# First query contraction step computed in plain fp32 straight from the staging ring, with the accumulation start flags and ring-reuse waits adapted to it

A Trainium2 kernel in raw Bass, reviewed for correctness before it was run.

## The reference

~~~python
import numpy as np
import jax
import jax.numpy as jnp
def _softmax(x, axis=-1):
    return jax.nn.softmax(x, axis=axis)
def _gelu(x):
    return jax.nn.gelu(x, approximate=True)
def _silu(x):
    return jax.nn.silu(x)
def _sigmoid(x):
    return jax.nn.sigmoid(x)
def _layernorm(x, axis=-1, eps=1e-05):
    m = jnp.mean(x, axis=axis, keepdims=True)
    v = jnp.var(x, axis=axis, keepdims=True)
    return (x - m) / jnp.sqrt(v + eps)
def _scatter_add(tgt, idx, src, axis=0):
    return tgt.at[idx].add(src)
def _segment_sum(src, seg, n):
    return jax.ops.segment_sum(src, seg, n)
kernel_name = 'mk_xattn_seq_d1_seqx_r4_473709'
def setup_inputs(seed: int=0):
    np.random.seed(seed)
    _w = jnp.asarray
    def _rec_inputs():
        import jax
        import jax.numpy as jnp
        _rk = jax.random.key(seed)
        x = -0.000125 + 0.9999 * jax.random.normal(jax.random.fold_in(_rk, 1), (2, 512, 512), jnp.float32)
        _lenS = 512 - jax.random.randint(jax.random.fold_in(_rk, 7), (2,), 0, max(1, 512 // 4) + 1, jnp.int32)
        _lenS2 = 1024 - jax.random.randint(jax.random.fold_in(_rk, 8), (2,), 0, max(1, 1024 // 4) + 1, jnp.int32)
        _ctx_1024P = jax.random.normal(jax.random.fold_in(_rk, 11), (2, 16, 256), jnp.float32)
        _ctx_1024c = jax.random.dirichlet(jax.random.fold_in(_rk, 511), 0.3 * jnp.ones((16,), jnp.float32), (2, 1024))
        _ctx_1024t = jnp.einsum('bsk,bkd->bsd', _ctx_1024c, _ctx_1024P)
        _ctx_1024t = _ctx_1024t * jax.lax.rsqrt(jnp.mean(jnp.square(_ctx_1024t)) + 1e-12) * 0.953939
        ctx_1024 = 4.13588e-05 + 0.999923 * (_ctx_1024t + 0.3 * jax.random.normal(jax.random.fold_in(_rk, 611), (2, 1024, 256), jnp.float32))
        return (x, ctx_1024)
    x, ctx_1024 = _rec_inputs()
    def _L0_xattn_setup():
        import jax, jax.numpy as jnp
        import numpy as np
        EPS = 1e-06
        def _rmsnorm(x, w):
            var = jnp.mean(jnp.square(x), axis=-1, keepdims=True)
            return x * jax.lax.rsqrt(var + EPS) * w
        key = jax.random.key(seed)
        ks = jax.random.split(key, 6)
        B, N, M = (4, 1024, 512)
        d_model, memory_dim = (512, 256)
        hidden_states = jax.random.normal(ks[0], (B, N, d_model), dtype=jnp.float32)
        memory = jax.random.normal(ks[1], (B, M, memory_dim), dtype=jnp.float32)
        W_mem = jax.random.normal(ks[2], (d_model, memory_dim), dtype=jnp.float32) / np.sqrt(memory_dim)
        W_gate = jax.random.normal(ks[3], (d_model, 2 * d_model), dtype=jnp.float32) / np.sqrt(2 * d_model)
        b_gate = jax.random.normal(ks[4], (d_model,), dtype=jnp.float32) * 0.01
        norm_w = jnp.ones((d_model,), dtype=jnp.float32)
        return {'hidden_states': hidden_states, 'memory': memory, 'W_mem': W_mem, 'W_gate': W_gate, 'b_gate': b_gate, 'norm_w': norm_w}
    _L0_xattn_all = _L0_xattn_setup()
    _L0_xattn_in = {k: v for k, v in _L0_xattn_all.items() if k in ('W_mem', 'W_gate', 'b_gate', 'norm_w')}
    del _L0_xattn_all
    return {'x': x, 'ctx_1024': ctx_1024, 'L0_xattn_W_mem': _L0_xattn_in['W_mem'], 'L0_xattn_W_gate': _L0_xattn_in['W_gate'], 'L0_xattn_b_gate': _L0_xattn_in['b_gate'], 'L0_xattn_norm_w': _L0_xattn_in['norm_w']}
def reference(x, ctx_1024, L0_xattn_W_mem, L0_xattn_W_gate, L0_xattn_b_gate, L0_xattn_norm_w):
    import jax
    import jax.numpy as jnp
    def _L0_xattn_ref(hidden_states, memory, W_mem, W_gate, b_gate, norm_w):
        import jax, jax.numpy as jnp
        import numpy as np
        EPS = 1e-06
        def _rmsnorm(x, w):
            var = jnp.mean(jnp.square(x), axis=-1, keepdims=True)
            return x * jax.lax.rsqrt(var + EPS) * w
        D = hidden_states.shape[-1]
        memory_proj = jnp.einsum('bme,de->bmd', memory, W_mem)
        scores = jnp.einsum('bnd,bmd->bnm', hidden_states, memory_proj) / jnp.sqrt(jnp.float32(D))
        attn = jax.nn.softmax(scores, axis=-1)
        memory_context = jnp.einsum('bnm,bmd->bnd', attn, memory_proj)
        gate_input = jnp.concatenate([hidden_states, memory_context], axis=-1)
        gate = jax.nn.sigmoid(jnp.einsum('bnf,df->bnd', gate_input, W_gate) + b_gate)
        fused = hidden_states + gate * memory_context
        return _rmsnorm(fused, norm_w)
    x = _L0_xattn_ref(x, ctx_1024, L0_xattn_W_mem, L0_xattn_W_gate, L0_xattn_b_gate, L0_xattn_norm_w)
    return x
_drawn_inputs = setup_inputs
def setup_inputs(seed=0):
    import zlib
    import numpy as np
    out = dict(_drawn_inputs(seed))
    spreads = {'L0_xattn_norm_w': (1.0, 0.2)}
    factors = {'L0_xattn_b_gate': 53.777}
    for name, (base, spread) in spreads.items():
        noise = np.random.default_rng([zlib.crc32(name.encode()), seed]).standard_normal(out[name].shape)
        drawn = base * np.exp(spread * noise) if base else spread * noise
        out[name] = jnp.asarray(drawn.astype(out[name].dtype))
    for name, factor in factors.items():
        out[name] = (out[name] * factor).astype(out[name].dtype)
    return out
~~~

## The kernel before

This version passed the check below.

~~~python
import concourse.bass as bass
from concourse import mybir
from contextlib import ExitStack
def xattn_kernel(nc, xT, ctxT, ctxN, w_mem, w_memT, w_gateT, x_rows, b_gate, norm_w, out):
    f32 = mybir.dt.float32
    f32r = mybir.dt.float32r
    ALU = mybir.AluOpType
    ACT = mybir.ActivationFunctionType
    AXIS = mybir.AxisListType
    P = 128
    B, _, KD, N = xT.shape
    KE, M = ctxT.shape[2:]
    KM = M // P
    D, E = KD * P, KE * P
    T = N // P
    BANK = 512
    SCALE = float(D) ** -0.5
    EPS = 1e-6
    RING = 10
    WARM = 35
    PAIRS = 3
    PROBS = 3
    assert N == BANK and D == BANK and M == 2 * BANK and KE == 2 and T == 4
    ctx = ExitStack()
    with ctx:
        def sb(name, shape, dt=f32):
            return ctx.enter_context(nc.sbuf_tensor(name, shape, dt))
        def pair(name, shape):
            return sb(name + "_hi", shape, f32r), sb(name + "_lo", shape, f32r)
        def sem(name):
            return ctx.enter_context(nc.semaphore(name))
        xT_s = pair("xT", [P, B, KD, N])
        ctxT_s = pair("ctxT", [P, KE, M])
        ctxN_s = pair("ctxN", [P, KM, E])
        wm_s = pair("wm", [P, KE, KD, P])
        wmT_s = pair("wmT", [P, KE, D])
        wgT_s = pair("wgT", [P, 2 * KD, D])
        qT_s = pair("qT", [P, KE, N])
        pT_s = pair("pT", [P, KM, N])
        aT_s = [w[:, KD:KD + KE] for w in wgT_s]
        wcT_s = [w[:].rearrange("p c k n -> p c (k n)") for w in wm_s]
        ring = sb("ring", [P, RING, BANK])
        QUAD = 32
        NQ = P // QUAD
        squares_of = [ring[:, 2 * n:2 * n + 2].rearrange("p a n -> p (a n)") for n in range(2)]
        placed = [ring[:, 2 * n:2 * n + 2].rearrange("p a n -> p (a n)") for n in range(2, 4)]
        passage = [nc.dram_tensor(f"passage{t}", [P, M], f32).ap() for t in range(T)]
        probs = sb("probs", [P, PROBS, M])
        ident = sb("ident", [P, P])
        warm = sb("warm", [P, P], mybir.dt.bfloat16)
        one = sb("one", [P, 1])
        table = sb("table", [P, 1])
        bias = sb("bias", [P, D])
        gain = sb("gain", [P, D])
        xr = sb("xr", [P, 2, D])
        gate = sb("gate", [P, 2, 1 + D])
        squares = sb("squares", [P, 1 + D])
        res = sb("res", [P, 2, D])
        neg_max = sb("neg_max", [P, B * T])
        row_sum = sb("row_sum", [P, B * T])
        inv_sum = sb("inv_sum", [P, B * T])
        mean_sq = sb("mean_sq", [P, B * T])
        left_sq = sb("left_sq", [P, 1])
        rstd = sb("rstd", [P, B * T])
        neg_half = sb("neg_half", [P, 1])
        wide = ctx.enter_context(nc.psum_tensor("wide", [P, PAIRS, 2, BANK], f32))
        acc = ctx.enter_context(nc.psum_tensor("acc", [P, 2, BANK], f32))
        blocks = []
        index_of = {}
        def block(key, src, operand, *place):
            hi, lo = (o[(slice(None), *place)] for o in operand)
            index_of[key] = len(blocks)
            blocks.append((src, hi, lo, key))
        def wm_block(c, half):
            ks = slice(half * KD // 2, (half + 1) * KD // 2)
            block(("wm", c, half), w_mem[:, c, ks], wm_s, c, ks)
        def xT_block(b, k):
            block(("xT", b, k), xT[b, :, k], xT_s, b, k)
        def ctxT_block(b, c, h):
            cols = slice(h * BANK, (h + 1) * BANK)
            block(("ctxT", b, c, h), ctxT[b, :, c, cols], ctxT_s, c, cols)
        def ctxN_block(b, j):
            rows = slice(2 * j, 2 * j + 2)
            block(("ctxN", b, j), ctxN[b, :, rows], ctxN_s, rows)
        def wgT_block(k):
            block(("wgT", k), w_gateT[:, k], wgT_s, k)
        wm_block(0, 0)
        xT_block(0, 0)
        wm_block(1, 0)
        xT_block(0, 1)
        wm_block(0, 1)
        xT_block(0, 2)
        wm_block(1, 1)
        xT_block(0, 3)
        for c in range(KE):
            for h in range(2):
                ctxT_block(0, c, h)
        for k in range(KD):
            xT_block(1, k)
        for k in range(KD, 2 * KD):
            wgT_block(k)
        for j in range(KM // 2):
            ctxN_block(0, j)
        for h in range(2):
            for c in range(KE):
                ctxT_block(1, c, h)
        for k in range(KD):
            wgT_block(k)
        for c in range(KE):
            block(("wmT", c), w_memT[:, c], wmT_s, c)
        for j in range(KM // 2):
            ctxN_block(1, j)
        NB = len(blocks)
        LAST = B * T - 1
        HALVES = (slice(0, D // 2), slice(D // 2, D))
        def slot(i):
            hi = blocks[i][1]
            if len(hi.shape) == 2:
                return ring[:, i % RING, 0:hi.shape[1]]
            a, c = hi.shape[1:]
            return ring[:, i % RING, 0:a * c].rearrange("p (a c) -> p a c", a=a)
        FIRST_ON_POOL = 28
        BY_ACT = (index_of["xT", 0, 0], index_of["xT", 0, 1])
        dve_lo = list(range(FIRST_ON_POOL))
        pool_lo = list(range(FIRST_ON_POOL, NB))
        loaded = [sem(f"loaded{i}") for i in range(NB)]
        vec_loaded = sem("vec_loaded")
        x_loaded = [sem(f"x_loaded{i}") for i in range(2)]
        stored = [sem(f"stored{i}") for i in range(2)]
        warm_set, one_set, neg_half_set = sem("warm_set"), sem("one_set"), sem("neg_half_set")
        eps_set = sem("eps_set")
        ones_set, ident_set = sem("ones_set"), sem("ident_set")
        act_ready = sem("act_ready")
        hi_act, lo_dve, lo_pool = sem("hi_act"), sem("lo_dve"), sem("lo_pool")
        q_sum, scores_sum, wc_sum, a_sum = sem("q_sum"), sem("scores_sum"), sem("wc_sum"), sem("a_sum")
        ga_sum, mc_sum = sem("ga_sum"), sem("mc_sum")
        ga_half, mc_half = sem("ga_half"), sem("mc_half")
        arg_half, tanh_half = sem("arg_half"), sem("tanh_half")
        turned, squared_up = sem("turned"), sem("squared_up")
        sent = [sem(f"sent{n}") for n in range(2)]
        landed = [sem(f"landed{n}") for n in range(2)]
        q_hi, q_lo = sem("q_hi"), sem("q_lo")
        maxed, exped, summed = sem("maxed"), sem("exped"), sem("summed")
        inv_done, normed = sem("inv_done"), sem("normed")
        pT_hi, pT_lo = sem("pT_hi"), sem("pT_lo")
        wc_hi, wc_lo = sem("wc_hi"), sem("wc_lo")
        a_hi, a_lo = sem("a_hi"), sem("a_lo")
        arg_done, tanh_done = sem("arg_done"), sem("tanh_done")
        gated, fused = sem("gated"), sem("fused")
        gated_half, fused_half = sem("gated_half"), sem("fused_half")
        squared, left_squared = sem("squared"), sem("left_squared")
        rstd_done, res_done = sem("rstd_done"), sem("res_done")
        last_gained, last_left, last_right = sem("last_gained"), sem("last_left"), sem("last_right")
        stored_left, stored_right = sem("stored_left"), sem("stored_right")
        def nth_tile(b, t):
            return T * b + t + 1
        def nth_chunk(b, c):
            return KE * b + c + 1
        uses = [("scores", 0), ("scores", 1), ("scores", 2), ("turn", 0), ("scores", 3), ("turn", 1),
                ("turn", 2), ("wc", 0), ("turn", 3)]
        uses += [("scores", 4), ("scores", 5), ("gate", 0), ("scores", 6), ("gate", 1), ("scores", 7)]
        uses += [("gate", j) for j in range(2, B * T)]
        def banks(kind, j):
            return uses.index((kind, j)) % PAIRS
        def wait_banks(eng, kind, j):
            n = uses.index((kind, j)) - PAIRS
            if n < 0:
                return
            kind, i = uses[n]
            if kind == "scores":
                eng.wait_ge(exped, i + 1)
            elif kind == "turn":
                eng.wait_ge(pT_lo, i + 1)
            elif kind == "wc":
                eng.wait_ge(wc_lo, KE)
            else:
                eng.wait_ge(gated, i + 1)
        def wait_hi(eng, i):
            eng.wait_ge(hi_act, i + 1)
        def wait_lo(eng, i):
            if i < FIRST_ON_POOL:
                eng.wait_ge(lo_dve, dve_lo.index(i) + 1)
            else:
                eng.wait_ge(lo_pool, pool_lo.index(i) + 1)
        def wait_place(eng, key):
            if key[0:2] == ("ctxT", 1):
                eng.wait_ge(scores_sum, T)
            if key[0:2] == ("ctxN", 1):
                eng.wait_ge(a_sum, nth_chunk(0, KE - 1))
        def by_quarter(operand, t):
            rows = operand[:, :, t * P:(t + 1) * P]
            return rows.rearrange("p k (q n) -> p q k n", q=NQ)
        def from_quarters(t):
            return placed[t % 2].rearrange("p (q k n) -> p q k n", q=NQ, k=KM)
        block_ctx = ctx.enter_context(nc.Block())
        @block_ctx.sync
        def _(sp):
            def load_x(j):
                sp.dma_start(xr[:, j % 2], x_rows[j]).then_inc(x_loaded[j % 2], 16)
            for i, (src, _, _, key) in enumerate(blocks):
                if i in BY_ACT:
                    continue
                if i >= RING:
                    wait_hi(sp, i - RING)
                    wait_lo(sp, i - RING)
                sp.dma_start(slot(i), src).then_inc(loaded[i], 16)
                if key == ("ctxT", 1, KE - 1, 1):
                    sp.dma_start(bias[:], b_gate.partition_broadcast(P)).then_inc(vec_loaded, 16)
                    sp.dma_start(gain[:], norm_w.partition_broadcast(P)).then_inc(vec_loaded, 16)
                    load_x(0)
                    load_x(1)
            def next_x(j):
                sp.wait_ge(fused, j - 1)
                load_x(j)
            def store(j):
                sp.wait_ge(res_done, j + 1)
                sp.dma_start(out[j], res[:, j % 2]).then_inc(stored[j % 2], 16)
            def send(t):
                sp.wait_ge(squared_up, t + 1)
                sp.dma_start(passage[t], squares_of[t % 2]).then_inc(sent[t % 2], 16)
            def fetch(t):
                if t < 2:
                    wait_lo(sp, NB - 1)
                else:
                    sp.wait_ge(pT_lo, T + t - 1)
                sp.wait_ge(sent[t % 2], 16 * (t // 2 + 1))
                quarters = passage[t].rearrange("(q j) (r f) -> r j q f", q=NQ, r=NQ)
                for r in range(NQ):
                    sp.dma_start(placed[t % 2][r * QUAD:(r + 1) * QUAD].rearrange("j (q f) -> j q f", q=NQ),
                                 quarters[r]).then_inc(landed[t % 2], 16)
            send(0)
            fetch(0)
            send(1)
            fetch(1)
            next_x(2)
            store(0)
            send(2)
            fetch(2)
            next_x(3)
            store(1)
            send(3)
            fetch(3)
            next_x(4)
            store(2)
            for j in range(3, LAST):
                if j + 2 < B * T:
                    next_x(j + 2)
                store(j)
            sp.wait_ge(last_left, 1)
            sp.dma_start(out[LAST, :, HALVES[0]], res[:, LAST % 2, HALVES[0]]).then_inc(stored_left, 16)
            for j, done in enumerate(stored):
                sp.wait_ge(done, 16 * (B * T // 2 - j))
            sp.wait_ge(stored_left, 16)
            sp.wait_ge(stored_right, 16)
        @block_ctx.gpsimd
        def _(pool):
            nc.gpsimd.memset(neg_half[:], -0.5).then_inc(neg_half_set, 1)
            nc.gpsimd.memset(ident[:], 1.0).then_inc(ones_set, 1)
            pool.wait_ge(ones_set, 1)
            nc.gpsimd.affine_select(ident[:], ident[:], [[-1, P]], ALU.is_equal, 0.0, base=0,
                                    channel_multiplier=1).then_inc(ident_set, 1)
            def split_lo(i):
                _, hi, lo, key = blocks[i]
                wait_hi(pool, i)
                wait_place(pool, key)
                nc.gpsimd.tensor_tensor(lo, slot(i), hi.bitcast(f32), ALU.subtract).then_inc(lo_pool, 1)
            def norm_factor(j):
                pool.wait_ge(squared, j + 1)
                col = slice(j, j + 1)
                nc.gpsimd.tensor_tensor(rstd[:, col], mean_sq[:, col], neg_half[:], ALU.pow)\
                    .then_inc(rstd_done, 1)
            for i in pool_lo:
                split_lo(i)
            pool.wait_ge(neg_half_set, 1)
            for j in range(B * T):
                norm_factor(j)
        @block_ctx.scalar
        def _(act):
            for i in BY_ACT:
                nc.scalar.dma_start(slot(i), blocks[i][0]).then_inc(loaded[i], 16)
            act.wait_ge(one_set, 1)
            nc.scalar.activation(table[:], one[:], ACT.Exp).then_inc(act_ready, 1)
            def split_hi(*ids):
                for i in ids:
                    _, hi, _, key = blocks[i]
                    act.wait_ge(loaded[i], 16)
                    wait_place(act, key)
                    nc.scalar.activation(hi, slot(i), ACT.Copy).then_inc(hi_act, 1)
            def query_hi(b, c):
                act.wait_ge(q_sum, nth_chunk(b, c))
                if b:
                    act.wait_ge(scores_sum, T)
                nc.scalar.activation(qT_s[0][:, c], acc[:, c], ACT.Copy, scale=SCALE).then_inc(q_hi, 1)
            def exponentials(j):
                act.wait_ge(maxed, j + 1)
                if j - PROBS >= T:
                    act.wait_ge(squared_up, j - PROBS - T + 1)
                elif j >= PROBS:
                    act.wait_ge(turned, j - PROBS + 1)
                nc.scalar.activation(probs[:, j % PROBS].rearrange("p (h m) -> p h m", h=2),
                                     wide[:, banks("scores", j)], ACT.Exp, bias=neg_max[:, j:j + 1],
                                     accum_out=row_sum[:, j:j + 1]).then_inc(exped, 1)
            def placed_hi(t):
                act.wait_ge(landed[t % 2], 16 * NQ * (t // 2 + 1))
                if t == 0:
                    act.wait_ge(a_sum, nth_chunk(0, KE - 1))
                nc.scalar.activation(by_quarter(pT_s[0], t), from_quarters(t), ACT.Copy).then_inc(pT_hi, 1)
            def turned_hi(j):
                act.wait_ge(turned, j + 1)
                rows = slice(j % T * P, (j % T + 1) * P)
                nc.scalar.activation(pT_s[0][:, :, rows],
                                     wide[:, banks("turn", j)].rearrange("p h (k n) -> p (h k) n", n=P),
                                     ACT.Copy).then_inc(pT_hi, 1)
            def weight_hi(c):
                act.wait_ge(wc_sum, c + 1)
                nc.scalar.activation(wcT_s[0][:, c], wide[:, banks("wc", 0), c], ACT.Copy).then_inc(wc_hi, 1)
            def attended_hi(b, c):
                act.wait_ge(a_sum, nth_chunk(b, c))
                if b:
                    act.wait_ge(mc_sum, nth_tile(b - 1, T - 1))
                nc.scalar.activation(aT_s[0][:, c], acc[:, c], ACT.Copy).then_inc(a_hi, 1)
            def gate_tanh(j):
                act.wait_ge(arg_done, j + 1)
                nc.scalar.activation(gate[:, j % 2, 1:], gate[:, j % 2, 1:], ACT.Tanh, scale=0.5)\
                    .then_inc(tanh_done, 1)
            def mean_square(j):
                act.wait_ge(fused, j + 1)
                if j == 0:
                    act.wait_ge(eps_set, 1)
                nc.scalar.activation(squares[:], gate[:, j % 2], ACT.Square, scale=SCALE,
                                     accum_out=mean_sq[:, j:j + 1]).then_inc(squared, 1)
            split_hi(0, 1, 2, 3, 4, 5, 6, 7, 8, 9)
            query_hi(0, 0)
            split_hi(10)
            query_hi(0, 1)
            split_hi(11, 12, 13)
            exponentials(0)
            split_hi(14, 15)
            exponentials(1)
            split_hi(16)
            exponentials(2)
            turned_hi(0)
            split_hi(17, 18)
            turned_hi(1)
            exponentials(3)
            query_hi(1, 0)
            split_hi(19)
            query_hi(1, 1)
            turned_hi(2)
            split_hi(20, 21)
            weight_hi(0)
            turned_hi(3)
            split_hi(22, 23)
            weight_hi(1)
            split_hi(*range(24, 34))
            attended_hi(0, 0)
            attended_hi(0, 1)
            split_hi(*range(34, NB))
            exponentials(4)
            exponentials(5)
            gate_tanh(0)
            placed_hi(0)
            mean_square(0)
            exponentials(6)
            gate_tanh(1)
            placed_hi(1)
            mean_square(1)
            exponentials(7)
            gate_tanh(2)
            mean_square(2)
            placed_hi(2)
            gate_tanh(3)
            placed_hi(3)
            mean_square(3)
            for c in range(KE):
                attended_hi(1, c)
            for j in range(T, LAST):
                gate_tanh(j)
                mean_square(j)
            for h, cols in enumerate(HALVES):
                half = gate[:, LAST % 2, 1:][:, cols]
                act.wait_ge(arg_half, h + 1)
                nc.scalar.activation(half, half, ACT.Tanh, scale=0.5).then_inc(tanh_half, 1)
            act.wait_ge(squared, LAST)
            act.wait_ge(fused_half, 1)
            left = slice(0, 1 + HALVES[0].stop)
            nc.scalar.activation(squares[:, left], gate[:, LAST % 2, left], ACT.Square,
                                 scale=SCALE, accum_out=left_sq[:]).then_inc(left_squared, 1)
            right = res[:, LAST % 2, HALVES[1]]
            act.wait_ge(last_gained, 2)
            act.wait_ge(rstd_done, LAST + 1)
            nc.scalar.activation(right, right, ACT.Copy, scale=rstd[:, LAST:]).then_inc(last_right, 1)
            act.wait_ge(last_right, 1)
            nc.scalar.dma_start(out[LAST, :, HALVES[1]], right).then_inc(stored_right, 16)
        @block_ctx.vector
        def _(dve):
            nc.vector.memset(warm[:].bitcast(mybir.dt.uint32), 0).then_inc(warm_set, 1)
            nc.vector.memset(one[:], 1.0).then_inc(one_set, 1)
            nc.vector.memset(gate[:, :, 0:1], (EPS * D) ** 0.5).then_inc(eps_set, 1)
            def split_lo(*ids):
                for i in ids:
                    _, hi, lo, key = blocks[i]
                    wait_hi(dve, i)
                    wait_place(dve, key)
                    nc.vector.tensor_tensor(lo, slot(i), hi.bitcast(f32), ALU.subtract).then_inc(lo_dve, 1)
            def query_lo(b, c):
                dve.wait_ge(q_hi, nth_chunk(b, c))
                nc.vector.scalar_tensor_tensor(out=qT_s[1][:, c], in0=acc[:, c], scalar=SCALE,
                                               in1=qT_s[0][:, c].bitcast(f32), op0=ALU.mult,
                                               op1=ALU.subtract).then_inc(q_lo, 1)
            def row_max(j):
                dve.wait_ge(scores_sum, j + 1)
                nc.vector.reduce_max(neg_max[:, j:j + 1], wide[:, banks("scores", j)], AXIS.XY,
                                     negate=True).then_inc(maxed, 1)
            def normalize(j):
                dve.wait_ge(exped, j + 1)
                nc.vector.reciprocal(inv_sum[:, j:j + 1], row_sum[:, j:j + 1]).then_inc(inv_done, 1)
                dve.wait_ge(inv_done, j + 1)
                nc.vector.tensor_scalar(probs[:, j % PROBS], probs[:, j % PROBS], inv_sum[:, j:j + 1], None,
                                        ALU.mult).then_inc(normed, 1)
            def square_up(t):
                dve.wait_ge(normed, T + t + 1)
                if t < 2:
                    wait_lo(dve, NB - 7 + 2 * t)
                    wait_hi(dve, NB - 7 + 2 * t)
                else:
                    dve.wait_ge(sent[t % 2], 16 * (t // 2))
                nc.vector.transpose(squares_of[t % 2].rearrange("p (r k n) -> p k r n", r=NQ, k=KM),
                                    probs[:, (T + t) % PROBS].rearrange("p (k r n) -> p k r n", r=NQ, k=KM))\
                    .then_inc(squared_up, 1)
            def placed_lo(t):
                dve.wait_ge(pT_hi, T + t + 1)
                nc.vector.tensor_tensor(by_quarter(pT_s[1], t), from_quarters(t),
                                        by_quarter(pT_s[0], t).bitcast(f32), ALU.subtract).then_inc(pT_lo, 1)
            def turned_lo(j):
                dve.wait_ge(pT_hi, j + 1)
                rows = slice(j % T * P, (j % T + 1) * P)
                nc.vector.tensor_tensor(pT_s[1][:, :, rows],
                                        wide[:, banks("turn", j)].rearrange("p h (k n) -> p (h k) n", n=P),
                                        pT_s[0][:, :, rows].bitcast(f32), ALU.subtract).then_inc(pT_lo, 1)
            def weight_lo(c):
                dve.wait_ge(wc_hi, c + 1)
                nc.vector.tensor_tensor(wcT_s[1][:, c], wide[:, banks("wc", 0), c],
                                        wcT_s[0][:, c].bitcast(f32), ALU.subtract).then_inc(wc_lo, 1)
            def attended_lo(b, c):
                dve.wait_ge(a_hi, nth_chunk(b, c))
                nc.vector.tensor_tensor(aT_s[1][:, c], acc[:, c], aT_s[0][:, c].bitcast(f32),
                                        ALU.subtract).then_inc(a_lo, 1)
            def gate_arg(j):
                if j == 0:
                    dve.wait_ge(vec_loaded, 32)
                dve.wait_ge(ga_sum, j + 1)
                if j >= 2:
                    dve.wait_ge(squared, j - 1)
                    dve.wait_ge(res_done, j - 1)
                nc.vector.tensor_tensor(gate[:, j % 2, 1:], wide[:, banks("gate", j), 0], bias[:], ALU.add)\
                    .then_inc(arg_done, 1)
            def gated_context(j):
                dve.wait_ge(tanh_done, j + 1)
                dve.wait_ge(mc_sum, j + 1)
                nc.vector.scalar_tensor_tensor(out=gate[:, j % 2, 1:], in0=gate[:, j % 2, 1:], scalar=1.0,
                                               in1=wide[:, banks("gate", j), 1], op0=ALU.add,
                                               op1=ALU.mult).then_inc(gated, 1)
            def fuse(j):
                dve.wait_ge(gated, j + 1)
                dve.wait_ge(x_loaded[j % 2], 16 * (j // 2 + 1))
                nc.vector.scalar_tensor_tensor(out=gate[:, j % 2, 1:], in0=gate[:, j % 2, 1:],
                                               scalar=0.5, in1=xr[:, j % 2],
                                               op0=ALU.mult, op1=ALU.add).then_inc(fused, 1)
            def finish(j):
                dve.wait_ge(rstd_done, j + 1)
                if j >= 2:
                    dve.wait_ge(stored[j % 2], 16 * (j // 2))
                nc.vector.scalar_tensor_tensor(out=res[:, j % 2], in0=gate[:, j % 2, 1:],
                                               scalar=rstd[:, j:j + 1], in1=gain[:],
                                               op0=ALU.mult, op1=ALU.mult).then_inc(res_done, 1)
            def finish_last():
                n = LAST % 2
                row = gate[:, n, 1:]
                for i, cols in enumerate(HALVES):
                    dve.wait_ge(ga_half, i + 1)
                    if i == 0:
                        dve.wait_ge(squared, LAST - 1)
                        dve.wait_ge(res_done, LAST - 1)
                    nc.vector.tensor_tensor(row[:, cols], wide[:, banks("gate", LAST), i, cols],
                                            bias[:, cols], ALU.add).then_inc(arg_half, 1)
                finish(LAST - 1)
                dve.wait_ge(x_loaded[n], 16 * (LAST // 2 + 1))
                for i, cols in enumerate(HALVES):
                    dve.wait_ge(tanh_half, i + 1)
                    dve.wait_ge(mc_half, i + 1)
                    nc.vector.scalar_tensor_tensor(out=row[:, cols], in0=row[:, cols], scalar=1.0,
                                                   in1=acc[:, i, cols], op0=ALU.add,
                                                   op1=ALU.mult).then_inc(gated_half, 1)
                    dve.wait_ge(gated_half, i + 1)
                    nc.vector.scalar_tensor_tensor(out=row[:, cols], in0=row[:, cols], scalar=0.5,
                                                   in1=xr[:, n, cols], op0=ALU.mult,
                                                   op1=ALU.add).then_inc(fused_half, 1)
                dve.wait_ge(fused_half, 2)
                dve.wait_ge(left_squared, 1)
                nc.vector.tensor_tensor_reduce(squares[:, 1 + HALVES[1].start:], row[:, HALVES[1]],
                                               row[:, HALVES[1]], 1.0 / D, left_sq[:], ALU.mult, ALU.add,
                                               mean_sq[:, LAST:]).then_inc(squared, 1)
                dve.wait_ge(stored[n], 16 * (LAST // 2))
                for cols in HALVES:
                    nc.vector.tensor_tensor(res[:, n, cols], row[:, cols], gain[:, cols], ALU.mult)\
                        .then_inc(last_gained, 1)
                dve.wait_ge(last_gained, 1)
                dve.wait_ge(rstd_done, LAST + 1)
                nc.vector.tensor_scalar(res[:, n, HALVES[0]], res[:, n, HALVES[0]], rstd[:, LAST:], None,
                                        ALU.mult).then_inc(last_left, 1)
            split_lo(0, 1, 2, 3, 4, 5, 6, 7, 8, 9)
            query_lo(0, 0)
            split_lo(10)
            query_lo(0, 1)
            split_lo(11, 12)
            row_max(0)
            split_lo(13)
            row_max(1)
            normalize(0)
            split_lo(14)
            row_max(2)
            split_lo(15)
            normalize(1)
            normalize(2)
            split_lo(16)
            turned_lo(0)
            split_lo(17)
            row_max(3)
            turned_lo(1)
            split_lo(18)
            normalize(3)
            query_lo(1, 0)
            split_lo(19)
            query_lo(1, 1)
            turned_lo(2)
            split_lo(20)
            weight_lo(0)
            split_lo(21)
            turned_lo(3)
            split_lo(22, 23)
            weight_lo(1)
            split_lo(24, 25, 26, 27)
            attended_lo(0, 0)
            attended_lo(0, 1)
            row_max(4)
            normalize(4)
            row_max(5)
            square_up(0)
            normalize(5)
            gate_arg(0)
            square_up(1)
            gated_context(0)
            fuse(0)
            row_max(6)
            placed_lo(0)
            finish(0)
            normalize(6)
            gate_arg(1)
            square_up(2)
            gated_context(1)
            fuse(1)
            row_max(7)
            placed_lo(1)
            finish(1)
            normalize(7)
            gate_arg(2)
            square_up(3)
            gated_context(2)
            fuse(2)
            placed_lo(2)
            finish(2)
            gate_arg(3)
            gated_context(3)
            fuse(3)
            placed_lo(3)
            finish(3)
            for c in range(KE):
                attended_lo(1, c)
            for j in range(T, LAST):
                gate_arg(j)
                if j > T:
                    finish(j - 1)
                gated_context(j)
                fuse(j)
            finish_last()
        @block_ctx.tensor
        def _(pe):
            HI, LO = 0, 1
            def keep_warm(n):
                for _ in range(n):
                    nc.tensor.matmul(wide[:, PAIRS - 1, 1, 0:P], warm[:], warm[:], start=True, stop=True)
            def queries(b, c, ks):
                if b and ks[0] == 0:
                    pe.wait_ge(q_lo, nth_chunk(b - 1, c))
                for k in ks:
                    wm_i, xT_i = index_of["wm", c, 2 * k // KD], index_of["xT", b, k]
                    for left, right in ((HI, HI), (LO, HI), (HI, LO)):
                        if (left, right) == (HI, HI):
                            wait_hi(pe, wm_i)
                            wait_hi(pe, xT_i)
                        elif left == LO:
                            wait_lo(pe, wm_i)
                        else:
                            wait_lo(pe, xT_i)
                        last = nc.tensor.matmul(acc[:, c], wm_s[left][:, c, k], xT_s[right][:, b, k],
                                                start=(k == 0 and (left, right) == (HI, HI)),
                                                stop=(k == KD - 1 and (left, right) == (HI, LO)))
                if ks[-1] == KD - 1:
                    last.then_inc(q_sum, 1)
            def scores(j):
                b, t = j // T, j % T
                rows = slice(t * P, (t + 1) * P)
                wait_banks(pe, "scores", j)
                for c in range(KE):
                    for h in range(2):
                        cols = slice(h * BANK, (h + 1) * BANK)
                        i = index_of["ctxT", b, c, h]
                        order = ((HI, HI), (HI, LO), (LO, HI)) if h == 0 else ((HI, HI), (LO, HI), (HI, LO))
                        for left, right in order:
                            if t == 0:
                                if (left, right) == (HI, HI):
                                    wait_hi(pe, i)
                                    pe.wait_ge(q_hi, nth_chunk(b, c))
                                elif right == LO:
                                    wait_lo(pe, i)
                                else:
                                    pe.wait_ge(q_lo, nth_chunk(b, c))
                            last = nc.tensor.matmul(wide[:, banks("scores", j), h], qT_s[left][:, c, rows],
                                                    ctxT_s[right][:, c, cols],
                                                    start=(c == 0 and (left, right) == (HI, HI)),
                                                    stop=(c == KE - 1 and (left, right) == order[-1]))
                last.then_inc(scores_sum, 1)
            def turn(j):
                if j == 0:
                    pe.wait_ge(ident_set, 1)
                wait_banks(pe, "turn", j)
                pe.wait_ge(normed, j + 1)
                by_position = wide[:, banks("turn", j)].rearrange("p h (k n) -> p (h k) n", n=P)
                for k in range(KM):
                    last = nc.tensor.transpose(by_position[:, k], probs[:, j % PROBS, k * P:(k + 1) * P],
                                               ident[:])
                last.then_inc(turned, 1)
            def gate_weights(c):
                if c == 0:
                    wait_banks(pe, "wc", 0)
                for left, right in ((HI, HI), (HI, LO), (LO, HI)):
                    for k in range(KD):
                        i = index_of["wgT", KD + k]
                        if c == 0 and (left, right) == (HI, HI):
                            wait_hi(pe, i)
                        if c == 0 and right == LO:
                            wait_lo(pe, i)
                        last = nc.tensor.matmul(wide[:, banks("wc", 0), c], wm_s[left][:, c, k],
                                                wgT_s[right][:, KD + k],
                                                start=(k == 0 and (left, right) == (HI, HI)),
                                                stop=(k == KD - 1 and left == LO))
                last.then_inc(wc_sum, 1)
            def attended(b):
                if b == 0:
                    pe.wait_ge(q_lo, nth_chunk(1, KE - 1))
                else:
                    pe.wait_ge(a_lo, nth_chunk(b - 1, KE - 1))
                pe.wait_ge(pT_hi, nth_tile(b, T - 1))
                for left, right in ((HI, HI), (LO, HI), (HI, LO)):
                    if right == LO:
                        pe.wait_ge(pT_lo, nth_tile(b, T - 1))
                    for k in range(KM):
                        i = index_of["ctxN", b, k // 2]
                        if (left, right) == (HI, HI):
                            wait_hi(pe, i)
                        elif left == LO:
                            wait_lo(pe, i)
                        for c in range(KE):
                            last = nc.tensor.matmul(acc[:, c], ctxN_s[left][:, k, c * P:(c + 1) * P],
                                                    pT_s[right][:, k],
                                                    start=(k == 0 and (left, right) == (HI, HI)),
                                                    stop=(k == KM - 1 and right == LO))
                            if k == KM - 1 and right == LO:
                                last.then_inc(a_sum, 1)
            def gate_from_x(j):
                b, rows = j // T, slice(j % T * P, (j % T + 1) * P)
                wait_banks(pe, "gate", j)
                for h, cols in enumerate(HALVES if j == LAST else (slice(0, D),)):
                    for left, right in ((HI, HI), (HI, LO), (LO, HI)):
                        for k in range(KD):
                            if j == 0 and (left, right) == (HI, HI):
                                wait_hi(pe, index_of["wgT", k])
                            if j == 0 and right == LO:
                                wait_lo(pe, index_of["wgT", k])
                            nc.tensor.matmul(wide[:, banks("gate", j), h, cols], xT_s[left][:, b, k, rows],
                                             wgT_s[right][:, k, cols],
                                             start=(k == 0 and (left, right) == (HI, HI)), stop=False)
            def gate_from_attended(j):
                b, rows = j // T, slice(j % T * P, (j % T + 1) * P)
                if j % T == 0:
                    pe.wait_ge(a_lo, nth_chunk(b, KE - 1))
                if j == 0:
                    pe.wait_ge(wc_lo, KE)
                for h, cols in enumerate(HALVES if j == LAST else (slice(0, D),)):
                    for left, right in ((HI, HI), (HI, LO), (LO, HI)):
                        for c in range(KE):
                            last = nc.tensor.matmul(wide[:, banks("gate", j), h, cols], aT_s[left][:, c, rows],
                                                    wcT_s[right][:, c, cols], start=False,
                                                    stop=(left == LO and c == KE - 1))
                    last.then_inc(ga_half if j == LAST else ga_sum, 1)
            def context(j):
                b, rows = j // T, slice(j % T * P, (j % T + 1) * P)
                for i, cols in enumerate(HALVES if j == LAST else (slice(0, D),)):
                    sums = acc[:, i, cols] if j == LAST else wide[:, banks("gate", j), 1]
                    for left, right in ((HI, HI), (HI, LO), (LO, HI)):
                        for c in range(KE):
                            if j == 0 and (left, right) == (HI, HI):
                                wait_hi(pe, index_of["wmT", c])
                            if j == 0 and right == LO:
                                wait_lo(pe, index_of["wmT", c])
                            last = nc.tensor.matmul(sums, aT_s[left][:, c, rows],
                                                    wmT_s[right][:, c, cols],
                                                    start=(c == 0 and (left, right) == (HI, HI)),
                                                    stop=(left == LO and c == KE - 1))
                    last.then_inc(mc_half if j == LAST else mc_sum, 1)
            pe.wait_ge(warm_set, 1)
            keep_warm(WARM)
            for k in range(KD // 2):
                for c in range(KE):
                    queries(0, c, (k,))
            for c in range(KE):
                queries(0, c, range(KD // 2, KD))
            scores(0)
            scores(1)
            scores(2)
            queries(1, 0, range(KD))
            turn(0)
            scores(3)
            turn(1)
            queries(1, 1, range(KD))
            turn(2)
            gate_weights(0)
            turn(3)
            gate_weights(1)
            attended(0)
            for t in range(T):
                if t == 0:
                    scores(4)
                if t < T - 1:
                    scores(5 + t)
                gate_from_x(t)
                gate_from_attended(t)
                context(t)
            gate_from_x(T)
            gate_from_x(T + 1)
            attended(1)
            gate_from_x(T + 2)
            for j in range(T, LAST):
                gate_from_attended(j)
                context(j)
            gate_from_x(LAST)
            gate_from_attended(LAST)
            context(LAST)
def kernel(x, ctx_1024, L0_xattn_W_mem, L0_xattn_W_gate, L0_xattn_b_gate, L0_xattn_norm_w):
    import numpy as np
    import concourse.bacc as bacc
    from concourse.bass_utils import run_bass_kernel_spmd
    P = 128
    x, mem, wm, wg = (np.asarray(a) for a in (x, ctx_1024, L0_xattn_W_mem, L0_xattn_W_gate))
    B, N, D = x.shape
    M, E = mem.shape[1:]
    KD, KE, KM = D // P, E // P, M // P
    arrays = {
        "xT": x.reshape(B, N, KD, P).transpose(0, 3, 2, 1),
        "ctxT": mem.reshape(B, M, KE, P).transpose(0, 3, 2, 1),
        "ctxN": mem.reshape(B, KM, P, E).transpose(0, 2, 1, 3),
        "w_mem": wm.reshape(KD, P, KE, P).transpose(1, 2, 0, 3),
        "w_memT": wm.reshape(D, KE, P).transpose(2, 1, 0),
        "w_gateT": wg.reshape(D, 2 * KD, P).transpose(2, 1, 0),
        "x_rows": x.reshape(B * N // P, P, D),
        "b_gate": np.asarray(L0_xattn_b_gate),
        "norm_w": np.asarray(L0_xattn_norm_w),
    }
    arrays = {name: np.ascontiguousarray(a) for name, a in arrays.items()}
    nc = bacc.Bacc("TRN2", target_bir_lowering=False, num_devices=1)
    args = [nc.dram_tensor(name, a.shape, mybir.dt.from_np(a.dtype), kind="ExternalInput").ap()
            for name, a in arrays.items()]
    out = nc.dram_tensor("out", (B * N // P, P, D), mybir.dt.float32, kind="ExternalOutput").ap()
    xattn_kernel(nc, *args, out)
    r = run_bass_kernel_spmd(nc, [arrays], core_ids=[0])
    return r.results[0]["out"].reshape(B, N, D)
~~~

## The change

The opening query matmuls used to wait until ScalarE and VectorE had split the first weight and activation blocks into high and low parts. This version computes the k = 0 term of batch 0 as one plain fp32 matmul per chunk, taken directly from the ring slots as soon as their loads land, so TensorE starts earlier. The remaining k steps accumulate onto that result with the split operands as before. A new semaphore, `plain_read`, tells the sync engine when the ring slots read this way may be refilled.

~~~diff
--- before.py
+++ after.py
@@ -120,8 +120,9 @@
             a, c = hi.shape[1:]
             return ring[:, i % RING, 0:a * c].rearrange("p (a c) -> p a c", a=a)
         FIRST_ON_POOL = 28
         BY_ACT = (index_of["xT", 0, 0], index_of["xT", 0, 1])
+        PLAIN = (index_of["wm", 0, 0], index_of["xT", 0, 0], index_of["wm", 1, 0])
         dve_lo = list(range(FIRST_ON_POOL))
         pool_lo = list(range(FIRST_ON_POOL, NB))
         loaded = [sem(f"loaded{i}") for i in range(NB)]
         vec_loaded = sem("vec_loaded")
@@ -138,8 +139,9 @@
         arg_half, tanh_half = sem("arg_half"), sem("tanh_half")
         turned, squared_up = sem("turned"), sem("squared_up")
         sent = [sem(f"sent{n}") for n in range(2)]
         landed = [sem(f"landed{n}") for n in range(2)]
+        plain_read = sem("plain_read")
         q_hi, q_lo = sem("q_hi"), sem("q_lo")
         maxed, exped, summed = sem("maxed"), sem("exped"), sem("summed")
         inv_done, normed = sem("inv_done"), sem("normed")
         pT_hi, pT_lo = sem("pT_hi"), sem("pT_lo")
@@ -202,8 +204,10 @@
                     continue
                 if i >= RING:
                     wait_hi(sp, i - RING)
                     wait_lo(sp, i - RING)
+                    if i - RING in PLAIN:
+                        sp.wait_ge(plain_read, 1 + (i - RING) // 2)
                 sp.dma_start(slot(i), src).then_inc(loaded[i], 16)
                 if key == ("ctxT", 1, KE - 1, 1):
                     sp.dma_start(bias[:], b_gate.partition_broadcast(P)).then_inc(vec_loaded, 16)
                     sp.dma_start(gain[:], norm_w.partition_broadcast(P)).then_inc(vec_loaded, 16)
@@ -589,8 +593,14 @@
             HI, LO = 0, 1
             def keep_warm(n):
                 for _ in range(n):
                     nc.tensor.matmul(wide[:, PAIRS - 1, 1, 0:P], warm[:], warm[:], start=True, stop=True)
+            def plain_queries(c):
+                wm_i, xT_i = index_of["wm", c, 0], index_of["xT", 0, 0]
+                pe.wait_ge(loaded[wm_i], 16)
+                pe.wait_ge(loaded[xT_i], 16)
+                nc.tensor.matmul(acc[:, c], slot(wm_i)[:, 0], slot(xT_i), start=True,
+                                 stop=False).then_inc(plain_read, 1)
             def queries(b, c, ks):
                 if b and ks[0] == 0:
                     pe.wait_ge(q_lo, nth_chunk(b - 1, c))
                 for k in ks:
@@ -603,9 +613,9 @@
                             wait_lo(pe, wm_i)
                         else:
                             wait_lo(pe, xT_i)
                         last = nc.tensor.matmul(acc[:, c], wm_s[left][:, c, k], xT_s[right][:, b, k],
-                                                start=(k == 0 and (left, right) == (HI, HI)),
+                                                start=(b == 1 and k == 0 and (left, right) == (HI, HI)),
                                                 stop=(k == KD - 1 and (left, right) == (HI, LO)))
                 if ks[-1] == KD - 1:
                     last.then_inc(q_sum, 1)
             def scores(j):
@@ -720,9 +730,11 @@
                                                     stop=(left == LO and c == KE - 1))
                     last.then_inc(mc_half if j == LAST else mc_sum, 1)
             pe.wait_ge(warm_set, 1)
             keep_warm(WARM)
-            for k in range(KD // 2):
+            for c in range(KE):
+                plain_queries(c)
+            for k in range(1, KD // 2):
                 for c in range(KE):
                     queries(0, c, (k,))
             for c in range(KE):
                 queries(0, c, range(KD // 2, KD))
~~~

## The check

The check is the build for the chip, then a run in the instruction-level simulator with its race detector on. The run must end, and the outputs must be finite and agree with the reference within bounds. The ways it can end:

A. it passes
B. a data race: two accesses to the same memory (SBUF, PSUM or DRAM) that nothing orders, a PSUM bank conflict among them
C. a semaphore race: a wait that different increments can meet, or an increment or clear that is not ordered with a wait and can change what the wait sees
D. deadlock or hang: instructions wait on each other for ever, whether the build finds the cycle, the simulator stops, or the run times out
E. NaN or inf turns up in an output or on the way
F. wrong values: finite, but they differ from the reference by more than the check allows
G. a read of memory that was never written or still holds another tile's data, or an access out of bounds
H. the build refuses the kernel: no space, an operand or instruction that the hardware rules do not allow, or a check of the builder such as low-precision accumulation
I. the chip stops the program with an error

## The review, before the run

**Ring slots now read by TensorE (highest risk).** Block order gives 0 = wm(0,0), 1 = xT(0,0), 2 = wm(1,0). With `RING = 10`, slots 0, 1 and 2 are refilled by blocks 10, 11 and 12, all issued from SP because `BY_ACT` is (1, 3).

The new readers are:
- `plain_queries(0)` reads slots 0 and 1, then raises `plain_read` to 1.
- `plain_queries(1)` reads slots 2 and 1, then raises `plain_read` to 2.

Slot 1 therefore has two TensorE readers, and its last read ends only at `plain_read` = 2.

The refill guard is `sp.wait_ge(plain_read, 1 + (i - RING) // 2)`:
- i = 10: 1 + 0//2 = 1. Slot 0 is read only by the first matmul, so this is enough.
- i = 11: 1 + 1//2 = 1. Slot 1 needs 2, so this is one short.
- i = 12: 1 + 2//2 = 2. This is enough, but it comes after DMA 11 has been issued.

Other waits that might cover i = 11 are `wait_hi(sp, 1)` (`hi_act >= 2`) and `wait_lo(sp, 1)` (`lo_dve >= 2`). ScalarE's first ten splits wait only on `loaded[i]`. VectorE's first ten wait only on `hi_act`. Neither chain contains a TensorE event, and block 10's waits add nothing past `plain_read >= 1`. So nothing orders the write of ctxT(0,1,1) into slot 1 after the second plain matmul's read.

The window is also real in time. The second matmul follows the first on TensorE, while SP is released by the first one's completion and can issue DMA 10 and then DMA 11 at once. DMA latency would probably leave the values right, but an ordering check does not rest on that.

**PSUM start flags.** `acc[:, 0]` and `acc[:, 1]` are separate 2 KiB banks. Each plain matmul has `start=True`. Batch 0's later matmuls get `start=False` through `b == 1 and k == 0 ...`, so they accumulate. Batch 1 still starts at k = 0. The Trainium skill's PSUM page says a first matmul clears only its own bank, so the two chunks do not disturb each other. Safe.

**k coverage.** The plain call does k = 0, `range(1, KD // 2)` does k = 1, and `range(KD // 2, KD)` does k = 2 and 3. Each term is counted once, and `q_sum` still rises once per chunk. Safe.

**Waits dropped with k = 0.** xT(0,0) hi and lo are read later by `gate_from_x`. The k = 1 step waits for block 3, that is `hi_act >= 4` and `lo_dve >= 4`. These are in-order counts that include block 1. The wm half-0 blocks are still waited for by name. Safe.

**Shapes and dtypes.** `slot(wm_i)[:, 0]` is [128, 128] fp32 and `slot(xT_i)` is [128, 512] fp32. The output is one bank. Both operands are plain fp32, the same type the existing transposes use. Safe.

**Uninitialised reads.** `pe.wait_ge(loaded[...], 16)` covers both operands of each matmul. Waiting on the full 16 is right. Safe.

**Deadlock.** Beyond `warm_set`, the plain matmuls need only loads 0 to 2, which are issued with no wait. `plain_read` reaches 2, the largest value any wait asks for. Safe.

**Semaphore order.** `plain_read` has a single incrementing engine, in program order, and is never cleared. One more semaphore keeps the count within the limit. Safe.

**Numerics.** Plain fp32 is at least as exact as the three-term split, and `SCALE` is still applied at evacuation. Safe.

**Least trust:** the threshold for i = 11 in the `PLAIN` guard, where the shared xT block is treated as if only chunk 0 read it.

A 5%, B 88%, C 1%, D 1%, E 0.5%, F 1.5%, G 1%, H 1.5%, I 0.5%

Forecast: B.

## The result

The version failed with a data race.

~~~text
RaceCondition: Single-core race (core 0)
WRITE(ring) without proper synchronization with prior op READ(ring) which is PE instruction #37, but this WRITE is only synchronized with PE instructions through #36. The current op is SDMA packets on HWDGE queue of SP (qSPDynamicHW) engines 0,1,2,3,4,5,6,7,8,9,10,11,12,13,14,15 (#9 on engine 0).
Prior Instruction I-773 :  PE Matmult wait:S[loaded1]>=16 out=[dt.float32@acc_set+512:[[1024, 128], [1, 512]]] in=[dt.float32@ring_set+512:[[5120, 128], [1, 512]], dt.float32@ring_set+1024:[[5120, 128], [1, 128]]] start_tensor_calc=True stop_tensor_calc=False tile_size=(128, 128) tile_position=(0, 0)  update:S[plain_read]++1
Current Instruction I-67 :  SP DMACopy wait:S[plain_read]>=1 out=[dt.float32@ring_set+512:[[5120, 128], [1, 512]]] in=[dt.float32@ctxT_set+1536:[[2048, 128], [1, 512]]] queue=qSPDynamicHW mode=Copy oob_is_err=True cce_op=AluOpType.bypass single_packet=False ant_dge_precooked=True  update:S[loaded11]+=16
~~~

## The repair

A later version passed the same check. Against the failing version:

~~~diff
--- before.py
+++ after.py
@@ -206,7 +206,7 @@
                     wait_hi(sp, i - RING)
                     wait_lo(sp, i - RING)
                     if i - RING in PLAIN:
-                        sp.wait_ge(plain_read, 1 + (i - RING) // 2)
+                        sp.wait_ge(plain_read, 1 if i - RING == PLAIN[0] else KE)
                 sp.dma_start(slot(i), src).then_inc(loaded[i], 16)
                 if key == ("ctxT", 1, KE - 1, 1):
                     sp.dma_start(bias[:], b_gate.partition_broadcast(P)).then_inc(vec_loaded, 16)
@@ -600,12 +600,13 @@
                 pe.wait_ge(loaded[xT_i], 16)
                 nc.tensor.matmul(acc[:, c], slot(wm_i)[:, 0], slot(xT_i), start=True,
                                  stop=False).then_inc(plain_read, 1)
-            def queries(b, c, ks):
+            PASSES = ((HI, HI), (LO, HI), (HI, LO))
+            def queries(b, c, ks, passes=PASSES):
                 if b and ks[0] == 0:
                     pe.wait_ge(q_lo, nth_chunk(b - 1, c))
                 for k in ks:
                     wm_i, xT_i = index_of["wm", c, 2 * k // KD], index_of["xT", b, k]
-                    for left, right in ((HI, HI), (LO, HI), (HI, LO)):
+                    for left, right in passes:
                         if (left, right) == (HI, HI):
                             wait_hi(pe, wm_i)
                             wait_hi(pe, xT_i)
@@ -735,7 +736,9 @@
                 plain_queries(c)
             for k in range(1, KD // 2):
                 for c in range(KE):
-                    queries(0, c, (k,))
+                    queries(0, c, (k,), PASSES[:2])
+                for c in range(KE):
+                    queries(0, c, (k,), PASSES[2:])
             for c in range(KE):
                 queries(0, c, range(KD // 2, KD))
             scores(0)
~~~

## Which parts matter

Each of these was run through the same check:

- only the part of the repair at lines 209 to 209 (from `sp.wait_ge(plain_read, 1 + (i - RING) // 2)`) of the failing version: passed the check
- only the part of the repair at lines 603 to 603 (from `def queries(b, c, ks):`) of the failing version: failed with a data race, as before

## Why

**The fault.** The refill guard gives slot 1 a threshold that counts one TensorE reader, but slot 1 has two. `plain_queries(c)` is called for c = 0 and c = 1. Both calls use `index_of["xT", 0, 0]`, block 1, as the moving operand. The first call reads blocks 0 and 1 and the second reads blocks 2 and 1. Each matmul ends with `.then_inc(plain_read, 1)`, so TensorE is done with slot 0 at 1, but with slots 1 and 2 only at 2.

The guard is `sp.wait_ge(plain_read, 1 + (i - RING) // 2)` with `RING = 10`:
- i = 10 gives 1 + 0 = 1, which is right.
- i = 11 gives 1 + 1 // 2 = 1, but 2 is needed.
- i = 12 gives 1 + 2 // 2 = 2, which is right, but it comes after the DMA for i = 11 has been issued.

Nothing else covers i = 11. `wait_hi(sp, 1)` and `wait_lo(sp, 1)` ask for `hi_act >= 2` and `lo_dve >= 2`. The early splits on ScalarE and VectorE depend on the loads and on each other, never on TensorE.

**How the message follows.** Counted from one, `keep_warm(WARM)` issues 35 matmuls and the plain matmuls are the 36th and 37th. The operands agree. The prior instruction writes `acc_set+512`, which is `acc[:, 1]`. It reads `ring_set+512` (slot 1) and `ring_set+1024` (slot 2), and it waits on `loaded1`. The current instruction writes `ring_set+512` from `ctxT_set+1536`, which is c = 1, h = 1, and updates `loaded11`. Its printed wait is `S[plain_read]>=1`, so it is "only synchronized with PE instructions through #36".

**The repair.** The line that removes the fault is `sp.wait_ge(plain_read, 1 if i - RING == PLAIN[0] else KE)`. `PLAIN[0]` is 0, so block 10 waits for 1, and blocks 11 and 12 wait for `KE`, which is 2. This cures the race: the DMA is now held until the second matmul has raised the semaphore, so the read comes before the write. The wait can be met, because the two plain matmuls need `warm_set` and the first three loads, none of which waits on `plain_read`, and they raise it to exactly 2. Run alone, this line passed.

The part at `def queries(b, c, ks):`, run alone, failed with the same race. It adds the tuple `PASSES` and a parameter, and leaves the order of passes and the ring guard as they were.

The remaining parts make the loop use that parameter and split the k = 1 passes into two loops over c. They change the order in which TensorE issues those terms, not the ring guard. No run of them without the guard line is shown, but the passing run without them shows that the cure does not need them.

**Not settled.** The run stopped at the race, so the values the failing version would have produced are not shown. The pass with line 209 alone shows that the plain fp32 term and the changed start flags meet the bounds.

## On a chip

It could do harm: nothing but timing keeps the refill of slot 1 behind the second matmul's read, and if the new bytes land first, chunk 1's query sums would take context data in place of activations, with no error raised. This rests on the code, and on the Trainium skill's DMA page ("DMA: Bandwidth & Descriptors"), which says completion is not in order per issuing engine, so block 2 may land late and hold the second matmul while SP already passes its wait. No chip run is shown, so how often it would happen is open.

## The review in hindsight

The review was right in letter and in place. The deciding step was to list the readers of each slot before evaluating the guard: "Slot 1 therefore has two TensorE readers, and its last read ends only at `plain_read` = 2." Putting i = 10, 11 and 12 into the formula then showed one entry short by one. It also closed the escape route by tracing `hi_act` and `lo_dve` back and finding no TensorE event in either. The tool named the same slot, the same reader and the same DMA.

One side remark about the window had no support. The review wrote "DMA latency would probably leave the values right", though it did not let the forecast rest on that. The second call has its own `pe.wait_ge(loaded[wm_i], 16)` on block 2, which the first call does not need. Blocks 0 and 1 can land, be split and be read by the first matmul while block 2 is still in flight. SP may then refill slot 1 before the second matmul starts. The window is therefore not bounded by one matmul's length, and the remark about values was not supported.

## What to carry to other kernels

When a new engine starts to read a ring buffer, list every reader of each slot, and check for each reading engine that the refill waits, directly or through other engines' waits, for a count that shows its last read of that slot complete. A formula over the slot index can hide a block that several consumers share, so evaluate it for each index it covers and compare with that list. A later refill's stronger wait does not protect an earlier refill, because it comes after the earlier DMA is issued. Check too whether waits that already stand before the refill trace back to the new reader; here the split waits traced to the loads, ScalarE and VectorE, and block 10's `plain_read` wait to the first plain matmul, none of them to the second.
